# A change to a kernel

A Trainium2 kernel in Tile for eight cores. Each change is traced through the code before it is run; then its result is given, and at the end why.

## The inputs

From the reference program:

~~~python
kernel_name = 'mk_audio_tower_d1_tok_audfeat512_r4_936d05'
~~~

The reference program's inputs, by name, type and shape, before any split over the cores:

~~~text
x: bfloat16 [64, 32, 250]
L0_tok_W_ve: bfloat16 [128, 32]
L0_tok_b_ve: bfloat16 [128]
L0_tok_W_lin: bfloat16 [128, 128]
L0_tok_b_lin: bfloat16 [128]
L0_attn_w_qkv: bfloat16 [384, 128]
L0_attn_w_out: bfloat16 [128, 128]
L0_attn_b_out: bfloat16 [128]
L0_ffn_attn_w: bfloat16 [128, 1]
L0_ffn_attn_b: bfloat16 [1]
L0_ffn_gate_w: bfloat16 [128, 8]
L0_ffn_gate_b: bfloat16 [8]
L0_ffn_w1: bfloat16 [8, 128, 512]
L0_ffn_b1: bfloat16 [8, 512]
L0_ffn_w2: bfloat16 [8, 512, 128]
L0_ffn_b2: bfloat16 [8, 128]
~~~

## The kernel

This version passes the check below. Parts that the changes do not touch are left out, as marked.

~~~python
import math
from contextlib import ExitStack
import numpy as np
import ml_dtypes
import concourse.bass as bass
import concourse.tile as tile
from concourse import mybir
from concourse.libnrt import (
    PhysicalAddress,
    get_dma_mask_from_physical,
    logical_to_physical_core_id,
)
F32 = mybir.dt.float32
BF = mybir.dt.bfloat16
# ... lines 15 to 17 left out
AX = mybir.AxisListType
T = 250
HT = 125
D = 128
NB = 8
NH = 8
# ... lines 24 to 42 left out
def _consts():
# ... lines 44 to 46 left out
    mdt = _smoothing().T
# ... lines 48 to 54 left out
    fk = np.zeros((128, T))
    for j in range(4):
        r = 32 * j + 16
        fq[r] = 1.0
        fk[r] = np.where(q < HT, -q, 0)
# ... lines 60 to 62 left out
        fk[r + 2] = (q >= HT)
        fk[r + 3] = 1.0
# ... lines 65 to 70 left out
    a = np.concatenate([eye, cen, md.reshape(128, 2 * T)], axis=1)
    b = np.concatenate([diag, p[:, None], fq, fk, row0, oc, dadd, np.zeros((128, 1)), bm], axis=1)
    return a.astype(ml_dtypes.bfloat16), b.astype(ml_dtypes.bfloat16)
def op(engine, dur, alloc=None, wait=(), sets=(), free=(), lag=0.0):
    return {engine: dur} if dur else engine, alloc, wait, sets, free, lag
class Scheduler:
    LAT = 0.2
    SELF = 0.13
    WINDOW = 0.05
    def __init__(self, slots):
        self.busy = {e: 0.0 for e in ("PE", "ACT", "DVE", "POOL", "SP")}
        self.events, self.tasks = {}, []
# ... lines 83 to 98 stand in the diff
            if task not in self.tasks:
                self.tasks.append(task)
        except StopIteration:
            if task in self.tasks:
                self.tasks.remove(task)
    def _after(self, point, engine):
        t, e = point
        return t if e is None else t + (self.SELF if e == engine and e != "PE" else 0.0 if e == engine else self.LAT)
    def _start(self, task, engine, _):
        _, alloc, wait, _, _, _ = task[3]
        t = max(self.busy[engine], self._after(task[4], engine))
        for w in wait:
            if w not in self.events:
                return None
            t = max(t, self._after(self.events[w], engine))
        slot = None
        if alloc is not None:
            free = [(self._after(v, engine), k) for k, v in self.slots.items() if k[0] in alloc and v is not None]
            if not free:
                return None
            f, slot = min(free)
            t = max(t, f)
        return t, slot
    def run(self):
        while self.tasks:
            ready = []
            for task in self.tasks:
                for option in task[3][0].items():
                    st = self._start(task, *option)
                    if st is not None:
                        ready.append((st[0] + option[1], st[0], task, st[1], option))
            best = {}
            for r in ready:
                if id(r[2]) not in best or r[0] < best[id(r[2])][0]:
                    best[id(r[2])] = r
            ready = list(best.values())
            first = min(ready, key=lambda r: r[1])
            engine = first[4][0]
            _, t, task, slot, (engine, dur) = min(
                (r for r in ready if r[4][0] == engine and r[1] <= first[1] + self.WINDOW),
                key=lambda r: (r[2][0], r[1]),
            )
            _, _, _, sets, free, lag = task[3]
            self.engine = engine
            end = t + dur
            self.busy[engine] = end
            for name in sets:
                self.events[name] = (end + lag, engine)
            task[4] = (end, engine)
            if slot is not None:
                self.slots[slot] = None
            self.slot = slot
            self._next(task)
            self.slot = None
            for tl in free:
                self.slots[self.slot_of.pop(tl())] = (end, engine)
            yield
def kernel(tc, ins, outs):
    nc = tc.nc
    PE, DVE, ACT, POOL, SP = nc.tensor, nc.vector, nc.scalar, nc.gpsimd, nc.sync
    out = outs[0]
    ca_np, cb_np = _consts()
    ca_d = nc.inline_tensor(ca_np, name="const_a")
    cb_d = nc.inline_tensor(cb_np, name="const_b")
    with ExitStack() as st:
        cp = st.enter_context(tc.sbuf_pool(name="consts", bufs=1))
        wk = st.enter_context(tc.sbuf_pool(name="work", bufs=2))
        ps_sc = st.enter_context(tc.psum_pool(name="ps_sc", bufs=1))
        ps_o = st.enter_context(tc.psum_pool(name="ps_o", bufs=1))
        ps_m = st.enter_context(tc.psum_pool(name="ps_m", bufs=1))
        sch = Scheduler([("sc", 0), ("sc", 1), ("po", 0), ("m", 0), ("m", 1), ("m", 2)])
        psum_of = [("m", i) for i in range(3)]
        pools = {"sc": ps_sc, "po": ps_o, "m": ps_m}
        def mt(shape, dt, name, kinds=("m",)):
            slot = sch.take(kinds, psum_of)
            tl = pools[slot[0]].tile(shape, dt, name=name, tag="%s%d" % slot)
            sch.slot_of[name_of(tl)] = slot
            return tl
        def name_of(tl):
            return id(tl)
        def rel(tl):
# ... lines 180 to 188 stand in the diff
        wlin = cp.tile([128, 128], BF, name="wlin")
# ... lines 190 to 195 stand in the diff
        SP.dma_start(out=cb[:], in_=cb_d[:, :])
        ediag = cb[0:HT, 0:HT]
        fq = cb[:, 126:126 + T]
        fk = cb[:, 126 + T:126 + 2 * T]
        row0 = cb[:, 126 + 2 * T:126 + 3 * T]
# ... lines 201 to 209 stand in the diff
        SP.dma_start(out=aw[:], in_=ins["L0_ffn_attn_w"][:, :])
        gw_b = cp.tile([128, NE], BF, name="gw_b")
        SP.dma_start(out=gw_b[:], in_=ins["L0_ffn_gate_w"][:, :])
        gb_b = cp.tile([128, NE], BF, name="gb_b")
        SP.dma_start(
            out=gb_b[:],
            in_=ins["L0_ffn_gate_b"][:].rearrange("(o e) -> o e", o=1).to_broadcast([128, NE]),
        )
        w2p = cp.tile([128, 4, 256], BF, name="w2p")
        POOL.memset(w2p[:], 0.0)
        wq_p = cp.tile([128, 8, 32], BF, name="wq_p")
        POOL.memset(wq_p[:], 0.0)
        wk_p = cp.tile([128, 8, 32], BF, name="wk_p")
        POOL.memset(wk_p[:], 0.0)
        brow = cp.tile([HT, 256], BF, name="brow")
        NQ = 4
        qpads, vaugs = [], []
        for i in range(NQ):
            qp = cp.tile([128, 2, 2, T], BF, name=f"qpad{i}")
            (POOL if i == 0 else DVE).memset(qp[:], 0.0)
            qpads.append(qp)
            va = cp.tile([HT, 2, NH, 17], BF, name=f"vaug{i}")
            POOL.memset(va[:, :, :, 16:17], 1.0)
            vaugs.append(va)
        gls = [cp.tile([HT, 2, 2, 9], BF, name=f"gl{i}") for i in range(4)]
        for gl in gls:
            POOL.memset(gl[:], 1.0)
        mhalf = cp.tile([HT, 4], F32, name="mhalf")
        POOL.memset(mhalf[:], -0.5)
        b1p = cp.tile([128, 512], BF, name="b1p")
        DVE.memset(b1p[:], 0.0)
        b2p = cp.tile([128, 128], BF, name="b2p")
        DVE.memset(b2p[:], 0.0)
        SP.dma_start(out=b1p[0:NE, :], in_=ins["L0_ffn_b1"][:, :])
        SP.dma_start(out=b2p[0:NE, :], in_=ins["L0_ffn_b2"][:, :])
        NH_BUF = 3
        hbufs = []
        for i in range(NH_BUF):
            hb = cp.tile([128, 4, 256], BF, name=f"hbuf{i}")
            POOL.memset(hb[:, :, T:256], 0.0)
            hbufs.append(hb)
        fqb = cp.tile([128, NB, 2, T], BF, name="fqb")
# ... lines 252 to 306 stand in the diff
            PE.matmul(wo_ps[:], lhsT=wout[:], rhs=ca[:, 0:256], start=True, stop=True)
            yield op("DVE", 0.33, free=[rel(wo_ps)])
            DVE.tensor_copy(wo[:], wo_ps[:])
            yield op("PE", 0.1, alloc="m")
            br_ps = mt([HT, 128], F32, "br_ps")
            PE.matmul(br_ps[:], lhsT=btok[:, 1:2].to_broadcast([128, HT]), rhs=ident, start=True, stop=True)
            yield op("DVE", 0.4, free=[rel(br_ps)])
            DVE.tensor_copy(brow[:].rearrange("p (j o) -> p j o", j=2), br_ps[:].unsqueeze(1).to_broadcast([HT, 2, 128]))
            yield op("POOL", 0.5, sets=["rest"])
            POOL.tensor_copy(awb[:], aw[:].to_broadcast([128, 128]))
            POOL.tensor_copy(gaw[:, 0:NE], gw_b[:])
            POOL.tensor_copy(gaw[:, NE:NE + 1], aw[:])
            POOL.tensor_copy(gb[:], gb_b[:])
            POOL.tensor_copy(iota[:], cb[:, 125:126])
        wv = cp.tile([128, 128], BF, name="wv")
        wo = cp.tile([128, 256], BF, name="wo")
        awb = cp.tile([128, 128], BF, name="awb")
        gaw = cp.tile([128, NE + 1], BF, name="gaw")
# ... lines 325 to 331 stand in the diff
            sq = wk.tile([128, 2, T], BF, name="sq", tag="sq" + own, bufs=2 if own else 4)
            DVE.tensor_tensor(out=sq[:], in0=hc[:], in1=hc[:], op=ALU.mult)
            yield op("PE", 0.2, alloc="m")
            var_ps = mt([HT, 4], F32, "var_ps")
            for i in range(2):
                for c in range(2):
                    PE.matmul(
                        var_ps[:, 2 * i + c:2 * i + c + 1], lhsT=sq[:, i, c * HT:(c + 1) * HT],
                        rhs=onec, start=(i == 0 and c == 0), stop=True, skip_group_check=True,
                    )
            yield op("DVE", 0.07, free=[rel(var_ps)])
            var = wk.tile([HT, 4], F32, name="var", tag="var" + own, bufs=4)
            DVE.tensor_scalar(out=var[:], in0=var_ps[:], scalar1=EPS, scalar2=None, op0=ALU.add)
            yield op("POOL", 0.98)
            rs = wk.tile([HT, 4], BF, name="rs", tag="rs" + own, bufs=4)
            POOL.tensor_tensor(out=rs[:], in0=var[:], in1=mhalf[:], op=ALU.pow)
            yield op("PE", 0.26, alloc="m")
            rb_ps = mt([128, 2, T], F32, "rb_ps")
            for i in range(2):
                for c in range(2):
                    PE.matmul(
                        rb_ps[:, i, c * HT:(c + 1) * HT],
                        lhsT=rs[:, 2 * i + c:2 * i + c + 1].to_broadcast([HT, 128]),
                        rhs=ident[0:HT, 0:HT], start=(i == 0 and c == 0), stop=True, skip_group_check=True,
                    )
            yield op("DVE", 0.59, free=[rel(rb_ps)], sets=sets)
# ... lines 358 to 411 stand in the diff
            mm = cp.tile([HT, 2, 2, 4, 32], BF, name="mm")
            DVE.memset(mm[:], 0.0)
            with tc.For_i(0, 4, 1) as i:
                h_ps = mt([128, 2, T], F32, "h_ps")
                for a in range(2):
                    PE.matmul(h_ps[:, a, :], lhsT=w2p[:, bass.ds(i, 1), 128:256].rearrange("p s o -> p (s o)"),
                              rhs=xs[:, a, :], start=(a == 0), stop=True, skip_group_check=True)
                nx = wk.tile([128, 2, T], BF, name="nx", tag="nx", bufs=1)
                for _ in layernorm(h_ps, bc[:, 0:1], nx, 'x'):
                    pass
                for a in range(2):
                    q_ps = mt([128, 2, T], F32, "q_ps")
                    k_ps = mt([128, 2, T], F32, "k_ps")
                    for g in range(2):
                        PE.matmul(q_ps[:, g, :], lhsT=wq_p[:, 4 * g:4 * g + 4, :].rearrange("p a b -> p (a b)"),
                                  rhs=nx[:, a, :], start=(g == 0), stop=True, skip_group_check=True)
                        PE.matmul(k_ps[:, g, :], lhsT=wk_p[:, 4 * g:4 * g + 4, :].rearrange("p a b -> p (a b)"),
                                  rhs=nx[:, a, :], start=(g == 0), stop=True, skip_group_check=True)
                    qx = wk.tile([128, 2, T], BF, name="qx", tag="qx", bufs=1)
                    DVE.scalar_tensor_tensor(
                        out=qx[:], in0=q_ps[:], scalar=1.0 / (4.0 * DECAY),
# ... lines 433 to 436 left out
                    qp = qpads[0]
                    for j in range(4):
                        DVE.tensor_copy(qp[32 * j:32 * j + 32, :, j % 2, :], qx[32 * j:32 * j + 32, :, :])
                    for g in range(2):
                        for j in range(4):
                            for c in range(2):
                                e_ps = mt([HT, T], F32, "e_ps")
                                rows = slice(64 * (j // 2), 64 * (j // 2) + 64)
                                PE.matmul(e_ps[:], lhsT=qp[rows, g, j % 2, c * HT:(c + 1) * HT], rhs=kx[rows, g, :],
                                          start=True, stop=False, skip_group_check=True)
                                PE.matmul(e_ps[:, c * HT:(c + 1) * HT], lhsT=dadd, rhs=ident[0:HT, 0:HT],
                                          start=False, stop=True, skip_group_check=True)
                                DVE.tensor_reduce(out=mm[:, c, g, j, 19:20], in_=e_ps[:], axis=AX.X, op=ALU.max, negate=True)
                    f_ps = mt([128, 2, T], F32, "f_ps")
                    for g in range(2):
                        for c in range(2):
                            PE.matmul(f_ps[:, g, c * HT:(c + 1) * HT], lhsT=mm[:, c, g].rearrange("p a b -> p (a b)"),
                                      rhs=ident[0:HT, 0:HT], start=(g == 0 and c == 0), stop=True, skip_group_check=True)
                    DVE.tensor_tensor(
                        out=fqb[:, bass.ds(i + 4 * a, 1), :, :].rearrange("p b g t -> p (b g) t"), in0=f_ps[:],
                        in1=fq.unsqueeze(1).to_broadcast([128, 2, T]), op=ALU.add,
                    )
            psum_of = [("m", i) for i in range(3)]
        n1 = [cp.tile([128, 2, T], BF, name=f"n1_{p}") for p in range(NB // 2)]
        n2 = [cp.tile([128, 2, T], BF, name=f"n2_{p}") for p in range(NB // 2)]
        attnT = [cp.tile([128, T], BF, name=f"attnT{b}") for b in range(NB)]
        oh = cp.tile([128, 2, NB], BF, name="oh")
        b1c = cp.tile([128, 4, 2 * NB], F32, name="b1c")
# ... lines 465 to 471 stand in the diff
                PE.matmul(
                    h_ps[:, i, :], lhsT=w2p[:, b % 4, 128:256], rhs=xs[:, b // 4, :],
                    start=(i == 0), stop=True, skip_group_check=True,
# ... lines 475 to 518 stand in the diff
            yield op("PE", 0.13, alloc="m", wait=[("n1", b // 2)] + [("pv", 4 * (b - NQ) + 3)] * (b >= NQ))
            v_ps = mt([HT, 2, 128], F32, "v_ps")
            for c in range(2):
                PE.matmul(
                    v_ps[:, c, :], lhsT=nT[:, c * HT:(c + 1) * HT], rhs=wv[:],
                    start=(c == 0), stop=True, skip_group_check=True,
                )
            yield op("DVE", 0.33, free=[rel(v_ps)], sets=[("v", b)])
            DVE.tensor_copy(va[:, :, :, 0:16], v_ps[:].rearrange("p c (h d) -> p c h d", h=8))
        outs_ps = {}
        def attention(t):
# ... lines 530 to 542 stand in the diff
            if on_pe:
                for jj in range(2):
                    PE.matmul(
                        sc[0:HT, jj, 0:500].rearrange("p (a t) -> p a t", a=2)[:, :, c * HT:(c + 1) * HT],
                        lhsT=ident[0:HT, 0:HT], rhs=dadd.unsqueeze(1).to_broadcast([HT, 2, HT]),
                        start=False, stop=True, skip_group_check=True,
                    )
            yield op("ACT", 0.884, free=[rel(sc)], wait=[("exp", t - 1)] * (t > 0), sets=[("exp", t)])
            pt = wk.tile([HT, 4, T], BF, name="pt", tag="pt", bufs=8)
            ACT.activation(
                pt[:].rearrange("p (a j) t -> p a (j t)", a=2), sc[0:HT, :, 0:500], ACTF.Exp, scale=DECAY
            )
            if not on_pe:
                yield op({"DVE": 0.33, "POOL": 1.1}, None)
                (DVE if sch.engine == "DVE" else POOL).tensor_tensor(
                    out=pt[:, :, c * HT:(c + 1) * HT], in0=pt[:, :, c * HT:(c + 1) * HT],
                    in1=ediag.unsqueeze(1).to_broadcast([HT, 4, HT]), op=ALU.mult,
                )
            yield op("PE", 0.21, alloc=("po",) if t % 4 == 0 else None, wait=[("v", b)] + [("pv", t - 1)] * (t > 0),
                     sets=[("pv", t)])
            if t % 4 == 0:
                outs_ps[b] = mt([128, 2, NH, 17], F32, "po", ("po",))
            po = outs_ps[b]
            for j in range(4):
                h = 4 * g + j
                for qc in range(2):
                    PE.matmul(
                        po[:, qc, h, :], lhsT=pt[:, j, 122 * qc:122 * qc + 128], rhs=va[:, c, h, :],
                        start=(c == 0 and g == 0 and j == 0 and qc == 0), stop=(c == 1),
                        skip_group_check=True,
                    )
        def attn_out(b):
            yield op("DVE", 0.165, wait=[("pv", 4 * b + 3)])
            po = outs_ps.pop(b)
# ... lines 577 to 593 left out
        def stage_max(p):
            yield op("PE", 0.26, alloc="m", wait=[("n2", p)])
# ... lines 596 to 602 left out
        def stage_post(p):
            yield op("PE", 0.52, alloc="m", wait=[("at", 2 * p), ("at", 2 * p + 1), "rest"])
# ... lines 605 to 619 left out
            g_sb = gls[p]
            DVE.tensor_copy(g_sb[:, :, :, 0:8], gs_ps[:, :, :, 0:8])
            yield op("DVE", 0.07, wait=[("mx", p)], free=[rel(gs_ps)])
# ... lines 623 to 644 left out
            bs = [b0, b0 + 1]
# ... lines 646 to 672 left out
        def loads(p):
            for b in (2 * p, 2 * p + 1):
                for k in range(2):
                    yield op("SP", 1.3, wait=[("idx", p)], sets=[("w", b, k)], lag=2.2)
# ... lines 677 to 686 left out
        def stage_hot(p):
            n, b0 = 2, 2 * p
            yield op("DVE", 0.07, wait=[("idx", p)])
# ... lines 690 to 718 left out
        def ffn(u):
            b, k = u // 2, u % 2
            p = b // 2
            nT = n2[p][:, b % 2, :]
            w1k = w1s[2 * b + k]
            yield op("PE", 1.03 if k == 0 and b < 4 else 0.52, alloc=("sc",), wait=[("n2", p), ("w", b, k), ("oh", p), ("score", 4 * NB - 1)]
# ... lines 725 to 735 left out
            if on_pe:
                yield op("ACT", 0.93, wait=before, sets=[("gelu", u)], free=[rel(h_ps)])
# ... lines 738 to 741 left out
            elif k == 0:
                yield op("DVE", 1.1, wait=[("b1", p)], free=[rel(h_ps)])
# ... lines 744 to 750 left out
                yield op("ACT", 0.93, wait=before, sets=[("gelu", u)])
                ACT.activation(h_sb[:, :, 0:T], hb[:], ACTF.Gelu)
            else:
                yield op("ACT", 1.41, wait=before + [("b1", p)], free=[rel(h_ps)], sets=[("gelu", u)])
# ... lines 755 to 757 left out
        def ffn_out(u):
            b, k = u // 2, u % 2
            h_sb = hbufs[u % NH_BUF]
            yield op("PE", 0.7, alloc=("po", "m") if k == 0 else None, wait=[("gelu", u)] + [("out", u - 1)] * (u > 0),
                     sets=[("out", u)])
# ... lines 763 to 773 left out
        def combine(b):
            p = b // 2
            yield op("ACT", 0.48, wait=[("out", 2 * b + 1)], free=[lambda: name_of(ys[b])], sets=[("eo", b)])
# ... lines 777 to 779 left out
            yield op("POOL", 0.5, wait=[("gts", p)])
# ... lines 781 to 784 left out
            yield op("DVE", 0.4, wait=[("res", b)], free=[lambda: name_of(res[b])])
# ... lines 786 to 797 left out
        def residual(b):
            yield op("PE", 0.27, alloc="m", wait=[("out", 2 * b + 1)], sets=[("res", b)])
            r_ps = mt([HT, 2, 128], F32, "r1_ps")
            for j in range(2):
                PE.matmul(r_ps[:, j, :], lhsT=xs[:, b // 4, j::2], rhs=w2p[:, b % 4, 0:128],
                          start=(j == 0), stop=False, skip_group_check=True)
                PE.matmul(r_ps[:, j, :], lhsT=attnT[b][:, j::2], rhs=wo[:, 0:128],
                          start=False, stop=True, skip_group_check=True)
            res[b] = r_ps
        RN = [2, 2, 1, 1, 1, 1]
        R0 = [sum(RN[:r]) for r in range(len(RN))]
        o_sb = [cp.tile([HT, n, 256], BF, name=f"o_sb{r}") for r, n in enumerate(RN)]
        gath = [cp.tile([HT, 8, n, 256], BF, name=f"gath{r}") for r, n in enumerate(RN)]
        out_v = out[:, :, :].rearrange("(r b) (p j) o -> p r b (j o)", r=8, j=2)
        def round_of(b):
            return max(r for r in range(len(RN)) if R0[r] <= b)
        with tc.collective(
            replica_groups=[list(range(8))], shared_outs=[g[:] for g in gath], sems=len(RN)
        ) as cc:
            E = mybir.EngineType
# ... lines 818 to 858 stand in the diff
                for b in range(NB):
                    sch.add(4 * b + AL, attn_out(b))
                for p in range(NB // 2):
                    sch.add(PP[p], stage_post(p))
                    sch.add(PP[p], stage_max(p))
                for u in range(2 * NB):
                    sch.add(30 + u, ffn(u))
                    sch.add(32 + u, ffn_out(u))
                for b in range(NB):
                    sch.add(32 + 2 * b, combine(b))
                    sch.add(32 + 2 * b, residual(b))
                for _ in sch.run():
# ... lines 871 to 903 left out
~~~

## The check

Each version is built for the chip and then run in the instruction-level simulator with its race detector on. The run must end, and the outputs must be finite and agree with the reference within bounds. A version can fail by a data race, a semaphore race, a deadlock, NaN or inf, wrong values, a read of memory that it has not written, or a refusal by the build. The simulator fills memory that was never written with NaN and refuses most reads of bytes that still belong to an earlier tile. Tile gives a tile its slot at its first write; tiles of one tag take their slots in the order in which the code first writes them, while other ready work may be reordered; a deadlock over slots is found when the kernel is built.

## Change 1, to the kernel above

~~~diff
--- before.py
+++ after.py
@@ -83,16 +83,12 @@
         self.slots = {s: (0.0, None) for s in slots}
         self.slot, self.slot_of, self.turn = None, {}, 0
     def take(self, kind, fallback):
-        if self.slot is not None and self.slot[0] in kind:
+        if self.slot is not None:
             return self.slot
         self.turn += 1
         return fallback[self.turn % len(fallback)]
-    def add(self, prio, gen, want=None):
-        task = [prio, len(self.tasks), gen, want, (0.0, None)]
-        if want is None:
-            self._next(task)
-        else:
-            self.tasks.append(task)
+    def add(self, prio, gen, point=(0.0, None)):
+        self._next([prio, len(self.tasks), gen, None, point])
     def _next(self, task):
         try:
             task[3] = next(task[2])
@@ -180,9 +176,10 @@
             return lambda: name_of(tl)
         nc.scalar.preload_act_table_set("exp_and_others")
         x_sb = cp.tile([128, 2, T], BF, name="x_sb")
-        SP.dma_start(out=x_sb[:], in_=ins["x"][:, :, :].rearrange("(g b) c t -> (b c) g t", g=2))
+        for g in range(2):
+            SP.dma_start(out=x_sb[:, g, :], in_=ins["x"][4 * g:4 * g + 4, :, :].rearrange("b c t -> (b c) t"))
         ca = cp.tile([128, 256 + 2 * T], BF, name="ca")
-        ACT.dma_start(out=ca[:], in_=ca_d[:, :])
+        ACT.dma_start(out=ca[:, 0:256], in_=ca_d[:, 0:256])
         ident = ca[:, 0:128]
         cen = ca[:, 128:256]
         mdt = ca[:, 256:].rearrange("p (c t) -> p c t", c=2)
@@ -190,6 +187,10 @@
         ACT.dma_start(out=wlin[:], in_=ins["L0_tok_W_lin"][:, :])
         wve = cp.tile([128, 32], BF, name="wve")
         ACT.dma_start(out=wve[:], in_=ins["L0_tok_W_ve"][:, :])
+        ACT.dma_start(out=ca[:, 256:], in_=ca_d[:, 256:])
+        bcol = cp.tile([128, 3], BF, name="bcol")
+        for i, nm in enumerate(["L0_tok_b_ve", "L0_tok_b_lin", "L0_attn_b_out"]):
+            SP.dma_start(out=bcol[:, i:i + 1], in_=ins[nm][:].rearrange("(p o) -> p o", o=1))
         wqkv = cp.tile([128, 3, 128], BF, name="wqkv")
         SP.dma_start(out=wqkv[:], in_=ins["L0_attn_w_qkv"][:, :].rearrange("(i o) h -> o i h", i=3))
         cb = cp.tile([128, 126 + 3 * T + 2 + HT + 1 + 128], BF, name="cb")
@@ -201,9 +202,6 @@
         dadd = cb[0:HT, 126 + 3 * T + 2:126 + 3 * T + 2 + HT]
         bmask = cb[:, 126 + 3 * T + 3 + HT:]
         onec = cb[:, 126 + 3 * T:126 + 3 * T + 1]
-        bcol = cp.tile([128, 3], BF, name="bcol")
-        for i, nm in enumerate(["L0_tok_b_ve", "L0_tok_b_lin", "L0_attn_b_out"]):
-            SP.dma_start(out=bcol[:, i:i + 1], in_=ins[nm][:].rearrange("(p o) -> p o", o=1))
         wout = cp.tile([128, 128], BF, name="wout")
         SP.dma_start(out=wout[:], in_=ins["L0_attn_w_out"][:, :])
         aw = cp.tile([128, 1], BF, name="aw")
@@ -252,55 +250,69 @@
         POOL.tensor_copy(fqb[:].rearrange("p b g t -> p (b g) t"), fq.unsqueeze(1).to_broadcast([128, 2 * NB, T]))
         w1s = [cp.tile([128, 512], BF, name=f"w1s{i}") for i in range(2 * NB)]
         w2s = [cp.tile([128, 4, 128], BF, name=f"w2s{i}") for i in range(2 * NB)]
-        xT_ps = mt([HT, 2, 2, 128], BF, "xT_ps")
-        for g in range(2):
+        any_bank = ("m", "po")
+        xT = cp.tile([HT, 2, 2, 128], BF, name="xT")
+        xs = cp.tile([128, 2, T], BF, name="xs")
+        wl = cp.tile([128, 256], BF, name="wl")
+        wve4 = cp.tile([128, 4, 32], BF, name="wve4")
+        btok = cp.tile([128, 2], BF, name="btok")
+        bc = cp.tile([128, 2], F32, name="bc")
+        def prep_x(g):
+            yield op("PE", 0.22, alloc=any_bank, wait=[("dma", f"x{g}"), ("dma", "ident")])
+            xT_ps = mt([HT, 2, 128], BF, "xT_ps")
             for c in range(2):
-                PE.transpose(xT_ps[:, c, g, :], x_sb[:, g, c * HT:(c + 1) * HT], ident)
-        xT = cp.tile([HT, 2, 2, 128], BF, name="xT")
-        ACT.copy(xT[:], xT_ps[:])
-        for i, dst in enumerate([wq_p, wk_p]):
-            t_ps = mt([128, 128], F32, "wt_ps")
-            PE.matmul(t_ps[:], lhsT=wqkv[:, i, :], rhs=ident, start=True, stop=True)
-            DVE.tensor_copy(dst[:, :, 0:16], t_ps[:].rearrange("p (h d) -> p h d", h=8))
-        wl_ps = mt([128, 256], F32, "wl_ps")
-        PE.matmul(wl_ps[:], lhsT=wlin[:], rhs=ca[:, 0:256], start=True, stop=True)
-        wl = cp.tile([128, 256], BF, name="wl")
-        DVE.tensor_copy(wl[:], wl_ps[:])
-        wve4 = cp.tile([128, 4, 32], BF, name="wve4")
-        DVE.tensor_copy(wve4[:], wve[:].unsqueeze(1).to_broadcast([128, 4, 32]))
-        xs_ps = mt([128, 2, T], F32, "xs_ps")
-        for g in range(2):
+                PE.transpose(xT_ps[:, c, :], x_sb[:, g, c * HT:(c + 1) * HT], ident)
+            yield op("ACT", 0.27, free=[rel(xT_ps)])
+            ACT.copy(xT[:, :, g, :], xT_ps[:])
+            yield op("PE", 0.42, alloc=any_bank, wait=[("dma", "mdt")])
+            xs_ps = mt([128, T], F32, "xs_ps")
             for c in range(2):
-                PE.matmul(
-                    xs_ps[:, g, :], lhsT=xT[:, c, g, :], rhs=mdt[0:HT, c, :],
-                    start=(g == 0 and c == 0), stop=(c == 1), skip_group_check=True,
-                )
-        xs = cp.tile([128, 2, T], BF, name="xs")
-        ACT.copy(xs[:], xs_ps[:])
-        w2_ps = mt([128, 256], F32, "w2_ps")
-        PE.matmul(w2_ps[:], lhsT=wve4[:].rearrange("p a b -> p (a b)"), rhs=wl[:], start=True, stop=True)
-        for s in range(4):
-            if s < 2:
-                DVE.tensor_copy(w2p[32 * s:32 * s + 32, s, :], w2_ps[32 * s:32 * s + 32, :])
-            else:
-                ACT.copy(w2p[32 * s:32 * s + 32, s, :], w2_ps[32 * s:32 * s + 32, :])
+                PE.matmul(xs_ps[:], lhsT=xT[:, c, g, :], rhs=mdt[0:HT, c, :], start=(c == 0), stop=(c == 1))
+            yield op("ACT", 0.27, free=[rel(xs_ps)], sets=[("xs", g)])
+            ACT.copy(xs[:, g, :], xs_ps[:])
+        def prep_w():
+            yield op("PE", 0.22, alloc=any_bank, wait=[("dma", "wlin"), ("dma", "ident")])
+            wl_ps = mt([128, 256], F32, "wl_ps")
+            PE.matmul(wl_ps[:], lhsT=wlin[:], rhs=ca[:, 0:256], start=True, stop=True)
+            yield op("DVE", 0.33, free=[rel(wl_ps)], sets=["wl"])
+            DVE.tensor_copy(wl[:], wl_ps[:])
+        def prep_w2():
+            yield op("DVE", 0.1, wait=[("dma", "wve")])
+            DVE.tensor_copy(wve4[:], wve[:].unsqueeze(1).to_broadcast([128, 4, 32]))
+            yield op("PE", 0.22, alloc=any_bank, wait=["wl"])
+            w2_ps = mt([128, 256], F32, "w2_ps")
+            PE.matmul(w2_ps[:], lhsT=wve4[:].rearrange("p a b -> p (a b)"), rhs=wl[:], start=True, stop=True)
+            def part(q, last):
+                yield op("ACT" if q % 2 else "DVE", 0.3, sets=[("w2p", q)], wait=[("w2p", 2)] * last,
+                         free=[rel(w2_ps)] * last)
+                (ACT.copy if q % 2 else DVE.tensor_copy)(w2p[32 * q:32 * q + 32, q, :], w2_ps[32 * q:32 * q + 32, :])
+            sch.events["w2"] = (sch.busy["PE"], "PE")
+            for q in range(4):
+                sch.add(q // 2 * 5, part(q, q == 3), point=sch.events["w2"])
         def prep_bias():
+            yield op("PE", 0.1, alloc=any_bank, wait=["wl", ("dma", "bcol")])
             bt_ps = mt([128, 4], F32, "bt_ps")
             PE.matmul(bt_ps[:, 0:1], lhsT=wl[:, 0:128], rhs=bcol[:, 0:1], start=True, stop=False, skip_group_check=True)
             PE.matmul(bt_ps[:, 0:1], lhsT=ident, rhs=bcol[:, 1:2], start=False, stop=True, skip_group_check=True)
             PE.matmul(bt_ps[:, 1:2], lhsT=wl[:, 0:128], rhs=bcol[:, 0:1], start=False, stop=False, skip_group_check=True)
             PE.matmul(bt_ps[:, 1:2], lhsT=ident, rhs=bcol[:, 1:2], start=False, stop=False, skip_group_check=True)
             PE.matmul(bt_ps[:, 1:2], lhsT=ident, rhs=bcol[:, 2:3], start=False, stop=True, skip_group_check=True)
+            yield op("DVE", 0.07, free=[rel(bt_ps)])
             DVE.tensor_copy(btok[:], bt_ps[:, 0:2])
+            yield op("PE", 0.05, alloc=any_bank)
             bc_ps = mt([128, 2], F32, "bc_ps")
             PE.matmul(bc_ps[:], lhsT=cen, rhs=btok[:], start=True, stop=True)
+            yield op("DVE", 0.07, free=[rel(bc_ps)], sets=["bc"])
             DVE.tensor_copy(bc[:], bc_ps[:])
-        btok = cp.tile([128, 2], BF, name="btok")
-        bc = cp.tile([128, 2], F32, name="bc")
-        def prep_v():
+        def prep_qk(i):
+            yield op("PE", 0.11, alloc=any_bank, wait=[("dma", "wqkv"), ("dma", "ident")])
             t_ps = mt([128, 128], F32, "wt_ps")
-            PE.matmul(t_ps[:], lhsT=wqkv[:, 2, :], rhs=ident, start=True, stop=True)
-            DVE.tensor_copy(wv[:], t_ps[:])
+            PE.matmul(t_ps[:], lhsT=wqkv[:, i, :], rhs=ident, start=True, stop=True)
+            yield op("DVE", 0.2, free=[rel(t_ps)], sets=[("wqk", i)])
+            if i == 2:
+                DVE.tensor_copy(wv[:], t_ps[:])
+            else:
+                DVE.tensor_copy((wq_p, wk_p)[i][:, :, 0:16], t_ps[:].rearrange("p (h d) -> p h d", h=8))
         def prep_rest():
             yield op("PE", 0.15, alloc="m")
             wo_ps = mt([128, 256], F32, "wo_ps")
@@ -325,7 +337,7 @@
         gb = cp.tile([128, NE], F32, name="gb")
         iota = cp.tile([128, 1], F32, name="iota")
         def layernorm(src_ps, bias_col, dst, own='', sets=()):
-            yield op("ACT", 0.56, free=[rel(src_ps)])
+            yield op("ACT", 0.56, free=[rel(src_ps)], wait=["bc"])
             hc = wk.tile([128, 2, T], BF, name="hc", tag="hc" + own, bufs=2 if own else 5)
             ACT.activation(hc[:], src_ps[:, :, :], ACTF.Identity, bias=bias_col)
             yield op("DVE", 0.33)
@@ -358,54 +370,59 @@
             DVE.tensor_tensor(out=dst[:], in0=hc[:], in1=rb_ps[:, :, :], op=ALU.mult)
         flag = cp.tile([1, 1], U32, name="flag")
         def guard_check():
-            gm = []
-            for w_p in (wq_p, wk_p):
+            gm, bs = [None, None], [None, None]
+            def first(i):
+                yield op("PE", 0.22, alloc=any_bank, wait=[("wqk", i)])
                 g_ps = mt([128, 2, 128], F32, "gm_ps")
                 for g in range(2):
-                    w = w_p[:, 4 * g:4 * g + 4, :].rearrange("p a b -> p (a b)")
+                    w = (wq_p, wk_p)[i][:, 4 * g:4 * g + 4, :].rearrange("p a b -> p (a b)")
                     PE.matmul(g_ps[:, g, :], lhsT=w, rhs=w, start=(g == 0), stop=True, skip_group_check=True)
-                g_sb = wk.tile([128, 2, 128], BF, name="gm", tag="gm")
-                DVE.tensor_tensor(out=g_sb[:], in0=g_ps[:], in1=bmask.unsqueeze(1).to_broadcast([128, 2, 128]), op=ALU.mult)
-                gm.append(g_sb)
-            yield 1
-            bs = []
-            for x, y in ((0, 1), (1, 0)):
+                yield op("DVE", 0.33, free=[rel(g_ps)], sets=[("gm", i)], wait=[("dma", "cb")])
+                gm[i] = wk.tile([128, 2, 128], BF, name="gm", tag="gm")
+                DVE.tensor_tensor(out=gm[i][:], in0=g_ps[:], in1=bmask.unsqueeze(1).to_broadcast([128, 2, 128]), op=ALU.mult)
+            def second(i):
+                yield op("PE", 0.22, alloc=any_bank, wait=[("gm", 0), ("gm", 1)])
                 b_ps = mt([128, 2, 128], F32, "gb_ps")
                 for g in range(2):
-                    PE.matmul(b_ps[:, g, :], lhsT=gm[x][:, g, :], rhs=gm[y][:, g, :],
+                    PE.matmul(b_ps[:, g, :], lhsT=gm[i][:, g, :], rhs=gm[1 - i][:, g, :],
                               start=(g == 0), stop=True, skip_group_check=True)
-                b_sb = wk.tile([128, 2, 128], BF, name="gB", tag="gB")
-                ACT.copy(b_sb[:], b_ps[:])
-                bs.append(b_sb)
-            yield 1
-            b2_ps = []
-            for x, y in ((1, 0), (0, 1)):
-                b_ps = mt([128, 2, 128], F32, "gb2_ps")
-                for g in range(2):
-                    PE.matmul(b_ps[:, g, :], lhsT=bs[x][:, g, :], rhs=bs[y][:, g, :],
-                              start=(g == 0), stop=True, skip_group_check=True)
-                b2_ps.append(b_ps)
+                yield op("ACT", 0.27, free=[rel(b_ps)], sets=[("gB", i)])
+                bs[i] = wk.tile([128, 2, 128], BF, name="gB", tag="gB")
+                ACT.copy(bs[i][:], b_ps[:])
+            for i in range(2):
+                sch.add(3, first(i))
+                sch.add(3, second(i))
+            yield op("PE", 0.22, alloc=any_bank, wait=[("gB", 0), ("gB", 1)])
+            c_ps = mt([128, 2, 128], F32, "gc_ps")
+            for g in range(2):
+                PE.matmul(c_ps[:, g, :], lhsT=bs[1][:, g, :], rhs=bs[0][:, g, :],
+                          start=(g == 0), stop=True, skip_group_check=True)
+            yield op("ACT", 0.27, free=[rel(c_ps)])
             b2 = wk.tile([128, 2, 128], F32, name="gB2", tag="gB2", bufs=1)
-            ACT.copy(b2[:], b2_ps[0][:])
-            yield 1
+            ACT.copy(b2[:], c_ps[:])
+            yield op("PE", 0.22, alloc=any_bank)
+            d_ps = mt([128, 2, 128], F32, "gd_ps")
+            for g in range(2):
+                PE.matmul(d_ps[:, g, :], lhsT=bs[0][:, g, :], rhs=bs[1][:, g, :],
+                          start=(g == 0), stop=True, skip_group_check=True)
+            yield op("DVE", 0.47, free=[rel(d_ps)])
             rows = wk.tile([128, 2], F32, name="rows", tag="rows", bufs=1)
             prod = wk.tile([128, 2, 128], F32, name="prod", tag="prod", bufs=1)
             for g in range(2):
-                DVE.scalar_tensor_tensor(out=prod[:, g, :], in0=b2[:, g, :], scalar=1.0, in1=b2_ps[1][:, g, :],
+                DVE.scalar_tensor_tensor(out=prod[:, g, :], in0=b2[:, g, :], scalar=1.0, in1=d_ps[:, g, :],
                                          op0=ALU.mult, op1=ALU.mult, accum_out=rows[:, g:g + 1])
             hm = wk.tile([128, 4], F32, name="hm", tag="hm", bufs=1)
             DVE.tensor_copy(hm[:], bmask[:, 0::32])
-            yield 1
+            yield op("PE", 0.1, alloc=any_bank)
             tr_ps = mt([1, 2, 4], F32, "tr_ps")
             for g in range(2):
                 PE.matmul(tr_ps[:, g, :], lhsT=rows[:, g:g + 1], rhs=hm[:], start=(g == 0), stop=True, skip_group_check=True)
-            yield 1
+            yield op("DVE", 0.07, free=[rel(tr_ps)])
             ok = wk.tile([1, 8], F32, name="ok", tag="ok", bufs=1)
             DVE.tensor_scalar(out=ok[:], in0=tr_ps[:].rearrange("p g h -> p (g h)"), scalar1=(4.0 * LIMIT / D) ** 8,
                               scalar2=None, op0=ALU.is_le)
-            okm = wk.tile([1, 1], F32, name="okm", tag="okm", bufs=1)
-            DVE.tensor_reduce(out=okm[:], in_=ok[:], axis=AX.X, op=ALU.min)
-            DVE.tensor_scalar(out=flag[:], in0=okm[:], scalar1=-1.0, scalar2=1.0, op0=ALU.mult, op1=ALU.add)
+            yield op("DVE", 0.07, sets=["flag"])
+            DVE.tensor_reduce(out=flag[:], in_=ok[:], axis=AX.X, op=ALU.min)
         def true_row_max():
             nonlocal psum_of
             psum_of = [("sc", i) for i in range(2)]
@@ -465,7 +482,7 @@
         gts = cp.tile([128, NB, 2], F32, name="gts")
         idx = cp.tile([128, NB, 8], U32, name="idx")
         def stage_ln1(p):
-            yield op("PE", 0.26, alloc="m")
+            yield op("PE", 0.26, alloc="m", wait=[("w2p", 2 * p % 4), ("w2p", 2 * p % 4 + 1), ("xs", p // 2)])
             h_ps = mt([128, 2, T], F32, "h_ps")
             for i in range(2):
                 b = 2 * p + i
@@ -475,44 +492,57 @@
                 )
             yield from layernorm(h_ps, bc[:, 0:1], n1[p], sets=[("n1", p)])
         q_of, k_of = {}, {}
-        def stage_q(b):
+        def qk_wait(b):
+            return [("n1", b // 2)] + [("pv", 4 * (b - NQ) + 3)] * (b >= NQ)
+        def stage_q(b, gs):
+            n = len(gs)
             nT = n1[b // 2][:, b % 2, :]
-            yield op("PE", 0.26, alloc="m", wait=[("n1", b // 2)] + [("pv", 4 * (b - NQ) + 3)] * (b >= NQ))
-            q_ps = mt([128, 2, T], F32, "q_ps")
-            for g in range(2):
+            yield op("PE", 0.13 * n, alloc="m", wait=qk_wait(b))
+            q_ps = mt([128, n, T], F32, "q_ps")
+            for g in gs:
                 PE.matmul(
-                    q_ps[:, g, :], lhsT=wq_p[:, 4 * g:4 * g + 4, :].rearrange("p a b -> p (a b)"), rhs=nT,
-                    start=(g == 0), stop=True, skip_group_check=True,
+                    q_ps[:, g - gs[0], :], lhsT=wq_p[:, 4 * g:4 * g + 4, :].rearrange("p a b -> p (a b)"), rhs=nT,
+                    start=(g == gs[0]), stop=True, skip_group_check=True,
                 )
-            yield op("DVE", 0.59, free=[rel(q_ps)])
-            q_sb = wk.tile([128, 2, T], BF, name="q_sb", tag="q_sb", bufs=4)
+            yield op("DVE", 0.06 + 0.265 * n, free=[rel(q_ps)])
+            q_sb = wk.tile([128, n, T], BF, name="q_sb", tag=f"q_sb{n}", bufs=4)
+            gsl = slice(gs[0], gs[-1] + 1)
             DVE.scalar_tensor_tensor(
                 out=q_sb[:], in0=q_ps[:], scalar=1.0 / (4.0 * DECAY),
-                in1=fqb[:, b, :, :], op0=ALU.mult, op1=ALU.add,
+                in1=fqb[:, b, gsl, :], op0=ALU.mult, op1=ALU.add,
             )
             qp = qpads[b % NQ]
             q_of[b] = qp
-            for j in range(4):
-                yield op("POOL", 0.54, sets=[("q", b)] if j == 3 else ())
-                if b == 0 and j % 2:
-                    ACT.copy(qp[32 * j:32 * j + 32, :, j % 2, :], q_sb[32 * j:32 * j + 32, :, :])
-                else:
-                    POOL.tensor_copy(qp[32 * j:32 * j + 32, :, j % 2, :], q_sb[32 * j:32 * j + 32, :, :])
-        def stage_k(b):
+            def copy(j):
+                last = {("qc", b, gs[0], i) for i in range(3)} if j == 3 else ()
+                sets = [("q", b, g) for g in gs] if j == 3 else [("qc", b, gs[0], j)]
+                yield op({"POOL": 0.27 * n, "ACT": 0.02 + 0.25 * n} if b == 0 else "POOL", None if b == 0 else 0.27 * n,
+                         sets=sets, wait=last)
+                eng = ACT.copy if sch.engine == "ACT" else POOL.tensor_copy
+                eng(qp[32 * j:32 * j + 32, gsl, j % 2, :], q_sb[32 * j:32 * j + 32, :, :])
+            if b == 0:
+                for j in range(4):
+                    sch.add(-1, copy(j), point=(sch.busy["DVE"], "DVE"))
+            else:
+                for j in range(4):
+                    yield from copy(j)
+        def stage_k(b, gs):
+            n = len(gs)
             nT = n1[b // 2][:, b % 2, :]
-            yield op("PE", 0.26, alloc="m", wait=[("n1", b // 2)] + [("pv", 4 * (b - NQ) + 3)] * (b >= NQ))
-            k_ps = mt([128, 2, T], F32, "k_ps")
-            for g in range(2):
+            yield op("PE", 0.13 * n, alloc="m", wait=qk_wait(b))
+            k_ps = mt([128, n, T], F32, "k_ps")
+            for g in gs:
                 PE.matmul(
-                    k_ps[:, g, :], lhsT=wk_p[:, 4 * g:4 * g + 4, :].rearrange("p a b -> p (a b)"), rhs=nT,
-                    start=(g == 0), stop=True, skip_group_check=True,
+                    k_ps[:, g - gs[0], :], lhsT=wk_p[:, 4 * g:4 * g + 4, :].rearrange("p a b -> p (a b)"), rhs=nT,
+                    start=(g == gs[0]), stop=True, skip_group_check=True,
                 )
-            yield op("DVE", 0.59, free=[rel(k_ps)], sets=[("k", b)])
-            k_sb = wk.tile([128, 2, T], BF, name="k_sb", tag="k_sb", bufs=5)
+            yield op("DVE", 0.06 + 0.265 * n, free=[rel(k_ps)], sets=[("k", b, g) for g in gs])
+            k_sb = wk.tile([128, n, T], BF, name="k_sb", tag=f"k_sb{n}", bufs=5)
             DVE.tensor_tensor(
-                out=k_sb[:], in0=k_ps[:], in1=fk.unsqueeze(1).to_broadcast([128, 2, T]), op=ALU.add
+                out=k_sb[:], in0=k_ps[:], in1=fk.unsqueeze(1).to_broadcast([128, n, T]), op=ALU.add
             )
-            k_of[b] = k_sb
+            for g in gs:
+                k_of[b, g] = k_sb[:, g - gs[0], :]
         def stage_v(b):
             nT = n1[b // 2][:, b % 2, :]
             va = vaugs[b % NQ]
@@ -530,13 +560,13 @@
             b, c, g = t // 4, t // 2 % 2, t % 2
             on_pe = c == 1 and g == 1
             yield op("PE", 0.66 if on_pe else 0.4, alloc=("sc",),
-                     wait=[("q", b), ("k", b)] + [("score", t - 1)] * (t > 0), sets=[("score", t)])
-            qp, k_sb, va = q_of[b], k_of[b], vaugs[b % NQ]
+                     wait=[("q", b, g), ("k", b, g)] + [("score", t - 1)] * (t > 0), sets=[("score", t)])
+            qp, k_sb, va = q_of[b], k_of[b, g], vaugs[b % NQ]
             sc = mt([128, 2, 512], F32, "sc", ("sc",))
             for jj in range(2):
                 rows = slice(64 * jj, 64 * jj + 64)
                 PE.matmul(
-                    sc[0:HT, jj, 0:500], lhsT=k_sb[rows, g, c * HT:(c + 1) * HT],
+                    sc[0:HT, jj, 0:500], lhsT=k_sb[rows, c * HT:(c + 1) * HT],
                     rhs=qp[rows, g, :, :].rearrange("p a t -> p (a t)"),
                     start=True, stop=not on_pe, skip_group_check=True,
                 )
@@ -818,41 +848,39 @@
             with tc.manual_schedule(engines={E.Activation, E.PE, E.DVE, E.Pool, E.SP}):
                 pending = []
                 QL, KL, VL, LL, AL, PP = 6, 5, 3, 16, 2, [14, 20, 26, 28]
-                def step(gen, n=1):
-                    for _ in range(n):
-                        want = next(gen, None)
-                    return want
-                ln0, ln1, gc = stage_ln1(0), stage_ln1(1), guard_check()
-                step(gc)
-                prep_bias()
-                step(ln0, 3)
-                step(gc)
-                step(ln0, 2)
-                step(gc)
-                step(ln0, 2)
-                step(ln1, 3)
-                step(gc, 2)
-                step(ln0, 1)
-                prep_v()
-                step(ln1, 1)
-                step(gc, 9)
-                step(ln0, 2)
-                want = step(ln1, 2)
-                unsafe = nc.values_load(flag[0:1, 0:1], min_val=0, max_val=1)
-                with tc.If(unsafe > 0):
+                for name, at in {"x0": 2.5, "ident": 2.7, "x1": 3.1, "wlin": 3.3, "wve": 3.4, "mdt": 3.8,
+                                 "bcol": 3.6, "wqkv": 4.4, "cb": 5.0}.items():
+                    sch.events["dma", name] = (at, None)
+                sch.busy.update(DVE=2.2, POOL=8.5, ACT=1.6)
+                sch.add(0, prep_x(0))
+                sch.add(0, prep_w())
+                sch.add(0, prep_w2())
+                sch.add(0, prep_bias())
+                sch.add(2, prep_x(1))
+                for i in range(3):
+                    sch.add(3 + i, prep_qk(i))
+                sch.add(0, stage_ln1(0))
+                sch.add(6, stage_ln1(1))
+                sch.add(3, guard_check())
+                for _ in sch.run():
+                    if all(e in sch.events for e in ("flag", ("n1", 0), ("wqk", 2))):
+                        break
+                safe = nc.values_load(flag[0:1, 0:1], min_val=0, max_val=1)
+                with tc.If(safe < 1):
                     true_row_max()
-                for gen in (stage_q(0), stage_k(0), stage_v(0)):
-                    step(gen, 9)
-                sch.add(0, ln1, want)
-                for name, at in (("n1", 0), 0.0), (("q", 0), 1.8), (("k", 0), 1.2), (("v", 0), 1.6):
-                    sch.events[name] = (at, None)
-                sch.busy["DVE"] = sch.busy["ACT"] = sch.busy["POOL"] = 1.4
+                now = max(sch.events["flag"][0], sch.events["n1", 0][0]) + 0.6
+                for e in sch.busy:
+                    sch.busy[e] = max(now, sch.busy[e])
+                for g in range(2):
+                    sch.add(-3 + g, stage_q(0, [g]))
+                    sch.add(-3 + g, stage_k(0, [g]))
+                sch.add(0, stage_v(0))
                 sch.add(8, prep_rest())
                 for p in (2, 3):
                     sch.add(8 * p - LL, stage_ln1(p))
                 for b in range(1, NB):
-                    sch.add(4 * b - QL, stage_q(b))
-                    sch.add(4 * b - KL, stage_k(b))
+                    sch.add(4 * b - QL, stage_q(b, [0, 1]))
+                    sch.add(4 * b - KL, stage_k(b, [0, 1]))
                     sch.add(4 * b - VL, stage_v(b))
                 for t in range(4 * NB):
                     sch.add(t, attention(t))
~~~

### Trace

1. Hunks in order.
 - `take`/`add`: the kind test goes; `add` primes every generator and takes `point`.
 - Loads: `x_sb` in two DMAs, `ca` split at column 256, `bcol` moved up.
 - Prep: straight code becomes tasks `prep_x`, `prep_w`, `prep_w2`, `prep_bias`, `prep_qk`, with PSUM from `("m","po")`.
 - `layernorm` waits on "bc".
 - `guard_check` becomes tasks; `flag` turns from unsafe to safe and is written by `tensor_reduce`.
 - `stage_ln1` gains waits.
 - `stage_q`/`stage_k` take `gs`; new tags `q_sb1`, `q_sb2`, `k_sb1`, `k_sb2`; `k_of` is keyed by (b, g).
 - `attention` waits per g.
 - Driver: modelled DMA times, a first `sch.run()` with a break, the If, then the second run.

2. `take`. An `any_bank` op may hold ("po", 0) while `mt` passes its default kinds ("m",). `if self.slot is not None: return self.slot` returns po, so the tile gets tag "po0". The largest prep tile is [128,256] F32 = 1024 B, and attention's po is 2·8·17·4 = 1088 B; both fit one 2 KiB bank. Banks: sc 2×2, po 1, m 3, total 8. After each task `self.slot = None`, so `true_row_max` still falls back to `psum_of`, which it sets to the two sc slots.

3. `add`. Priming runs a generator to its first yield, and no printed generator calls `mt` before that yield. `guard_check` calls `sch.add` inside its own priming, which only appends `first` and `second`. `prep_w2` adds parts while its own slot is set, but `part` reaches its yield without `mt`. `task not in self.tasks` compares lists that differ at least in the generator object. The bookkeeping holds.

4. Loads. x has 8 batches; `4 * g:4 * g + 4` merged over (b c) gives the 128 rows of the former "(g b) c t -> (b c) g t" at that g. `ca[:, 0:256]` covers `ident` and `cen`; `ca[:, 256:]` covers `mdt`. Together they write all 256+2T columns, both before any reader in code order. `bcol` gets the same three columns.

5. `prep_x`. For g=0 two transposes write [125,128] each into `xT_ps` [HT,2,128] BF, and ACT copies them to `xT[:, :, 0, :]`. `xs_ps` [128,250] accumulates c=0 (start) and c=1 (stop) and goes to `xs[:, 0, :]`. g=1 does the same. Each slot is freed by the op that emits its only reader.

6. `w2_ps` has four readers but only part 3 frees it. Could the slot be reused before part 0 or 1 is emitted? All share the point of the PE end. On DVE part 0 (priority 0) and part 2 (priority 5) start at the same time, so 0 goes first. On ACT part 1 can start at once, while part 3 waits on ("w2p", 2), set after part 2. The order is 0 before 2 before 3, and 1 before 3; the slot outlives its readers.

7. Slot exhaustion in the first run: there are four slots. `stage_ln1(0)` and `(1)` may each hold an `h_ps` while waiting for "bc". The remaining two serve `prep_bias`, `prep_qk` and the guard; each holder's freeing op waits only for an event already set, such as ("dma","cb"), or for nothing. `prep_bias` therefore gets slots and sets "bc". `ready` does not become empty.

8. `stage_ln1` waits: p=0 → w2p 0, 1 and xs 0; p=1 → w2p 2, 3 and xs 0; p=2 → w2p 0, 1 and xs 1; p=3 → 2, 3 and xs 1. These match `w2p[:, b % 4, ...]` and `xs[:, b // 4, :]`.

9. Guard arithmetic. `gm[i]` comes from wq_p or wk_p; `second(0)` is gm0ᵀgm1 and `second(1)` is gm1ᵀgm0, as before. c_ps uses (bs1, bs0) and d_ps (bs0, bs1), as the former pair did. `scalar_tensor_tensor` has one PSUM tensor, `d_ps`, beside SBUF `b2`; the Trainium skill's PSUM page allows VectorE just one PSUM tensor input. gm and gB take two tiles each, with bufs=2.

10. Flag sense. `ok` is 1.0 or 0.0 by `is_le`; the minimum over eight is 1 only if every head is safe. `tc.If(safe < 1)` enters on 0, the former meaning of `unsafe > 0`. Is a U32 output of `tensor_reduce` legal? Output goes to SBUF, the value is an exact 0 or 1, and min accumulates nothing; `mm`, a BF output of a max reduce, is the printed neighbour. The skill names no dtype bar for this, so a small builder risk stays.

11. The break. Could it leave `xs[:, 1, :]`, `wk_p` or `bc` unwritten for `true_row_max`? The break needs ("n1", 0), whose POOL pow cannot start before the modelled 8.5. `prep_x(1)` is ready at 3.1 and its matmul at 3.8, with short ops, so it is emitted earlier. "flag" implies wqk 0 and 1; n1 implies bc. wqk 2 is named, so `wv` exists for `stage_v(0)`. Part 3 of w2p is likewise early.

12. Open PSUM at the If. The flag chain lands near 9 in the model; pow of ln1(0) ends near 9.5, and its last DVE op starts near 10.1. ln1(1)'s pow ends near 10.5, so its `rb_ps` comes after the break. Even otherwise it would sit in m or po, while the branch uses sc.

13. `stage_q(0, [g])`: q_ps [128,1,T]; `gsl` is 0:1 or 1:2; `in1=fqb[:, 0, gsl, :]` has shape [128,1,T]. The four copies write `qp[32j.., gsl, j%2, :]` from q_sb [32,1,T]. Could ("q",0,g) be set before copies 0 to 2 are emitted? `last` makes j=3 wait on qc 0, 1, 2 with the same gs[0]. Engines: dict with dur None, so `op` keeps the dict; `sch.engine` picks ACT or POOL, both SBUF to SBUF.

14. Middle and last trips: b=4 waits pv 3; b=7 waits pv 15. q_sb2 has 4 buffers, b=5 reuses b=1's after pv 7, by which time b=1's copies are emitted. k_sb2 has 5, b=6 reuses b=1's and waits pv 11. b=0 uses two tiles each of q_sb1 and k_sb1. Added SBUF is about 4.5 KB, far from the limit as printed sizes go.

15. `attention`: t=0 waits ("q",0,0), ("k",0,0); t=1 g=1; t=31 ("q",7,1). Both producers set a key per g in gs. `k_of[b, g]` is a [128,T] view, so `k_sb[rows, c*HT:...]` is the former operand.

16. Removed pieces: the hand `step` order and preset events. The second run keeps unfinished tasks and real events; `now` only raises busy times. Hidden stages could name ("q", b), but no printed line does.

17. Weighing: no fault was found. The riskiest new access is the partial emission before the If, closed by the wait for ("n1", 0), which POOL's 8.5 delays past all prep; next is reuse of `w2_ps`, closed by `wait=[("w2p", 2)] * last`. The version is expected to pass, with residual risk in the U32 reduce.

Verdict before the run: it passes the check (chance of passing: 82 in 100).

### Result

The version passed the check.

## Why change 1 passed

A near version deadlocked:

~~~text
concourse.bass_interp.DeadlockException: Deadlock detected!
Tile v_ps_627 (needed by I-628, InstMatmult from kernel.py::539) is waiting for a slot of tag 'm2' of pool 'ps_m' (bufs=1); all of that tag's slots are held by rb_ps_385.
If the tiles on a line above must be live at the same time, raise bufs= for their tag or give some of them another tag.
Core 0, ins I-629, InstMatmult from kernel.py::539 deadlocked waiting for instruction I-628, InstMatmult from kernel.py::539 to start in instruction I-629
Core 0, ins I-630, InstTensorCopy from kernel.py::544 deadlocked waiting for instruction I-628, InstMatmult from kernel.py::539 to complete in instruction I-630
[cut]
~~~

From that version to this one (the hunks that bear on the fault; 2 others are left out):

~~~diff
--- before.py
+++ after.py
@@ -856,18 +869,17 @@
                 with tc.If(safe < 1):
                     true_row_max()
-                for gen in (stage_q(0), stage_k(0), stage_v(0)):
-                    for _ in gen:
-                        pass
                 now = max(sch.events["flag"][0], sch.events["n1", 0][0]) + 0.6
                 for e in sch.busy:
-                    sch.busy[e] = max(now + (1.4 if e in ("DVE", "ACT", "POOL") else 0.4), sch.busy[e])
-                for name, at in (("q", 0), 1.8), (("k", 0), 1.2), (("v", 0), 1.6):
-                    sch.events[name] = (now + at, None)
+                    sch.busy[e] = max(now, sch.busy[e])
+                for g in range(2):
+                    sch.add(-3 + g, stage_q(0, [g]))
+                    sch.add(-3 + g, stage_k(0, [g]))
+                sch.add(0, stage_v(0))
                 sch.add(8, prep_rest())
                 for p in (2, 3):
                     sch.add(8 * p - LL, stage_ln1(p))
                 for b in range(1, NB):
-                    sch.add(4 * b - QL, stage_q(b))
-                    sch.add(4 * b - KL, stage_k(b))
+                    sch.add(4 * b - QL, stage_q(b, [0, 1]))
+                    sch.add(4 * b - KL, stage_k(b, [0, 1]))
                     sch.add(4 * b - VL, stage_v(b))
                 for t in range(4 * NB):
~~~

The easiest place to break was the hand-over at the If, where `stage_ln1(1)` is suspended and may hold a PSUM slot. The rule comes from the code and the message: the former tile's last reader must not come, on the in-order queues, behind work that waits for the new tile to take the slot.

The near version drained `stage_q(0)`, `stage_k(0)` and `stage_v(0)` with `for _ in gen: pass`. No slot was then chosen, so `take` fell to `fallback[self.turn % len(fallback)]`; three consecutive calls visit all three m slots, occupied or not. The message shows `v_ps_627` waiting for 'm2', held by `rb_ps_385`. That holder is `stage_ln1(1)`'s: `true_row_max` draws its `rb_ps` from sc, `stage_ln1(2)` and `(3)` are added only later, and `stage_ln1(0)`'s reader is emitted when ("n1", 0) is set, an event that the `now` line already reads. The held tile's DVE multiply was still unemitted, so it would come behind I-630, which waits for I-628.

This version uses `sch.add(-3 + g, stage_q(0, [g]))`, its `stage_k` twin and `sch.add(0, stage_v(0))`. `_start` offers only slots with `v is not None`; a held slot is None until the op that frees it has emitted its reader. The remaining layernorm therefore emits its multiply before the slot is reused. The fallback survives for `true_row_max`, which draws the two sc slots, free at that point.

On a chip. No chip run of this version is shown, and a pass in the simulator leaves that open.

The trace in hindsight. The forecast was right, but step 12 closed the deciding risk wrongly. "The flag chain lands near 9" is false: from `wqkv` at 4.4, the printed durations and latencies give about 10.1 even without contention from the other tasks. "so its `rb_ps` comes after the break" is likely false: the printed difference comes after the first run, and in the near version `rb_ps_385` precedes `v_ps_627` in an m slot. "it would sit in m or po" is loose rather than false, since `rb_ps` has `alloc="m"`; the step compared that slot only with the branch's sc and not with the m tiles drawn after the If.

Steps 2, 7 and 16 held the useful facts, slots through the allocator and unfinished tasks kept, but never joined them to the open tile. The pass settles the U32 reduce doubt for the builder and simulator only.

To carry over. When a scheduler run is cut short and code then draws PSUM tiles, list the slots that suspended generators still hold, and check that each new tile goes through the allocator, or that a fixed rotation draws only slots free at that point.
